# A change to a kernel

A Trainium2 kernel in Tile for eight cores. Each change is traced through the code before it is run; then its result is given, and at the end why.

## The inputs

From the reference program:

~~~python
kernel_name = 'mk_adj_resnorm_d2_adj_r2_282e44'
~~~

The reference program's inputs, by name, type and shape, before any split over the cores:

~~~text
x: bfloat16 [8, 1024, 128]
adj: bfloat16 [1024, 1024]
L0_gnn_W1: bfloat16 [128, 256]
L0_gnn_W2: bfloat16 [256, 512]
L0_gnn_W3: bfloat16 [512, 128]
L1_gnn_Wg0: bfloat16 [128, 128]
L1_gnn_bg0: bfloat16 [128]
L1_gnn_Wg1: bfloat16 [128, 128]
L1_gnn_bg1: bfloat16 [128]
L1_gnn_Wih: bfloat16 [4, 512, 128]
L1_gnn_Whh: bfloat16 [4, 512, 128]
L1_gnn_bih: bfloat16 [4, 512]
L1_gnn_bhh: bfloat16 [4, 512]
~~~

## The kernel

This version passes the check below.

~~~python
from contextlib import ExitStack
import concourse.bass as bass
import concourse.tile as tile
from concourse import mybir
from concourse.replica_groups import get_cc_xor_peer_info
ENG = mybir.EngineType
BF = mybir.dt.bfloat16
F32 = mybir.dt.float32
ACT = mybir.ActivationFunctionType
ALU = mybir.AluOpType
PSUM = bass.MemoryType.PSUM
P = 128
EPS = 1e-5
STREAMS = ((0, 384), (384, 768), (768, 1024))
GATES = (1, 0, 3, 2)
def input_shard_spec():
    return {"x": (("core_a", "core_b", "hbm"), None, None)}
def kernel(tc, ins, outs):
    nc = tc.nc
    out = outs[0]
    x, adj = ins["x"], ins["adj"]
    with (
        tc.tile_pool(name="const", bufs=1) as const,
        tc.tile_pool(name="work", bufs=2) as work,
        tc.tile_pool(name="cell", bufs=4) as cell,
    ):
        ones = const.tile([P, 512], BF, name="ones")
        nc.vector.memset(ones[:], 1.0)
        xs = const.tile([P, 8, P], BF, name="xs")
        nc.scalar.dma_start(out=xs[:], in_=x[0].rearrange("(t p) f -> p t f", p=P))
        w1 = const.tile([P, 256], BF, name="w1")
        nc.scalar.dma_start(out=w1[:], in_=ins["L0_gnn_W1"][:, :])
        at = const.tile([P, 8, 1024], BF, name="at")
        wt = const.tile([P, 8, 1024], BF, name="wt")
        for nt in range(8):
            nc.sync.dma_start_transpose(
                out=at[:, :, nt * P:(nt + 1) * P], in_=adj[nt * P:(nt + 1) * P, :]
            )
        w2 = const.tile([P, 2, 512], BF, name="w2")
        nc.sync.dma_start(out=w2[:], in_=ins["L0_gnn_W2"].rearrange("(k p) h -> p k h", p=P))
        w3 = const.tile([P, 4, P], BF, name="w3")
        nc.sync.dma_start(out=w3[:], in_=ins["L0_gnn_W3"].rearrange("(k p) h -> p k h", p=P))
        wg = []
        for l in range(2):
            t = const.tile([P, P], BF, name=f"wg{l}")
            nc.sync.dma_start(out=t[:], in_=ins[f"L1_gnn_Wg{l}"][:, :])
            wg.append(t)
        bg0 = const.tile([P, P], BF, name="bg0")
        nc.sync.dma_start(out=bg0[:], in_=ins["L1_gnn_bg0"].rearrange("(o h) -> o h", o=1).to_broadcast([P, P]))
        bg1_all = const.tile([P, P], BF, name="bg1_all")
        nc.sync.dma_start(out=bg1_all[:], in_=ins["L1_gnn_bg1"].rearrange("(o h) -> o h", o=1).to_broadcast([P, P]))
        wihT = const.tile([P, 1, 2048], BF, name="wihT")
        whhT = const.tile([P, 1, 1536], BF, name="whhT")
        nc.sync.dma_start_transpose(out=wihT[:], in_=ins["L1_gnn_Wih"].rearrange("s g h -> (s g) h"))
        nc.sync.dma_start_transpose(out=whhT[:], in_=ins["L1_gnn_Whh"][1:4].rearrange("s g h -> (s g) h"))
        bias = const.tile([P, 2048], BF, name="bias")
        nc.gpsimd.memset(bias[:], 0.0)
        nc.sync.dma_start(out=bias[0:1, :], in_=ins["L1_gnn_bih"].rearrange("(o s) g -> o (s g)", o=1))
        nc.sync.dma_start(out=bias[1:2, :], in_=ins["L1_gnn_bhh"].rearrange("(o s) g -> o (s g)", o=1))
        mhalf = const.tile([P, 8], F32, name="mhalf")
        nc.vector.memset(mhalf[:], -0.5)
        frac = const.tile([P, 1], BF, name="frac")
        nc.vector.memset(frac[:], 1.0 / P)
        ident = const.tile([P, P], BF, name="ident")
        nc.gpsimd.memset(ident[:], 1.0)
        nc.gpsimd.affine_select(
            out=ident[:], in_=ident[:], pattern=[[-1, P]], base=0, channel_multiplier=1,
            compare_op=ALU.is_equal, fill=0.0,
        )
        warm = work.tile([P, 1], BF, name="warm")
        nc.scalar.activation(warm[:], ones[:, 0:1], ACT.Sigmoid)
        early = const.tile([P, 2, 2, P], BF, name="early")
        late = const.tile([P, 3, 2, P], BF, name="late")
        mine = [early[:], late[:, 0], late[:, 1], late[:, 2]]
        every = [const.tile([P, 8, 2, 2, P], BF, name="every0")]
        every += [const.tile([P, 8, 2, P], BF, name=f"every{i}") for i in range(1, 4)]
        def centered(t, k, name):
            s = work.tile([P, k], F32, name="s" + name)
            for i in range(0, k, 2):
                nc.vector.tensor_reduce(
                    out=s[:, i:i + 2], in_=t[:, i:i + 2, :], axis=mybir.AxisListType.X, op=ALU.add, negate=True
                )
            nc.vector.tensor_scalar_mul(out=s[:], in0=s[:], scalar1=1.0 / P)
            c = const.tile([P, k, P], BF, name="c" + name)
            nc.gpsimd.tensor_tensor(
                out=c[:], in0=t[:], in1=s[:].rearrange("p (k o) -> p k o", o=1).to_broadcast([P, k, P]), op=ALU.add
            )
            return c
        yb = const.tile([P, 1024], BF, name="yb")
        sq = const.tile([P, 1024], BF, name="sq")
        u0 = const.tile([P, 8, P], BF, name="u0")
        rstd = const.tile([P, 8], F32, name="rstd")
        toss = const.tile([P, 2], F32, name="toss")
        h0T = const.tile([P, 1024], BF, name="h0T")
        u1 = const.tile([P, 8, P], BF, name="u1")
        x1T = const.tile([P, 1024], BF, name="x1T")
        epst = const.tile([P, 1], F32, name="epst")
        nc.vector.memset(epst[:], EPS)
        cmat = const.tile([P, P + 1], BF, name="cmat")
        nc.gpsimd.memset(cmat[:, P:], 1.0 / P)
        nc.gpsimd.tensor_scalar(out=cmat[:, :P], in0=ident[:], scalar1=1.0 / P, scalar2=None, op0=ALU.subtract)
        H = const.tile([P, 1024], BF, name="H")
        last = const.tile([P, 256], BF, name="last")
        psum = ExitStack()
        banks = psum.enter_context(tc.tile_pool(name="banks", bufs=8, space=PSUM))
        if True:
            free = [banks.tile([P, 512], F32, name="bank") for _ in range(8)]
            a2p = [[free.pop(0) for nh in range(2)] for c in range(2)]
            def mm():
                free.append(free.pop(0))
                return free[-1]
            def take():
                return free.pop(0)
            ps = mm()
            for i in range(8):
                nc.tensor.matmul(ps[:], lhsT=ones[:, :P], rhs=ones[:], start=True, stop=True)
            h1 = const.tile([P, 8, 256], BF, name="h1")
            def layer2(i):
                for nh in range(i // 4 + 1):
                    hi = min(i + 1, nh * 4 + 4)
                    for c in range(2):
                        nc.tensor.matmul(
                            a2p[c][nh][:, :hi * P - nh * 512], lhsT=h1[:, i, c * P:(c + 1) * P],
                            rhs=wt[:, i, nh * 512:hi * P], start=i == nh * 4, stop=i == 7, skip_group_check=True,
                        )
                    if nh == i // 4:
                        for mt in range(i):
                            for c in range(2):
                                nc.tensor.matmul(
                                    a2p[c][nh][:, i * P - nh * 512:(i + 1) * P - nh * 512],
                                    lhsT=h1[:, mt, c * P:(c + 1) * P], rhs=wt[:, mt, i * P:(i + 1) * P],
                                    start=False, stop=False, skip_group_check=True,
                                )
            manual = ExitStack()
            manual.enter_context(tc.manual_schedule(engines={ENG.PE, ENG.Activation, ENG.DVE, ENG.Pool, ENG.SP}))
            a1s = [None] * 8
            def layer1(nt):
                ns = slice(nt * P, (nt + 1) * P)
                nc.vector.tensor_tensor(out=wt[:, :, ns], in0=at[:, :, ns], in1=at[:, :, ns], op=ALU.mult)
                ps = mm()
                for mt in range(8):
                    nc.tensor.matmul(ps[:, :P], lhsT=xs[:, mt, :], rhs=wt[:, mt, ns], start=mt == 0, stop=mt == 7)
                a1s[nt] = work.tile([P, P], BF, name="a1")
                nc.scalar.activation(a1s[nt][:], ps[:, :P], ACT.Copy)
            def expand1(nt):
                ps = mm()
                nc.tensor.matmul(ps[:, :256], lhsT=a1s[nt][:], rhs=w1[:], start=True, stop=True)
                nc.scalar.activation(h1[:, nt, :], ps[:, :256], ACT.Relu)
            xT = const.tile([P, 512], BF, name="xT")
            xcT = const.tile([P, 512], BF, name="xcT")
            def turn():
                ps = mm()
                for mt in range(4):
                    nc.tensor.matmul(ps[:, mt * P:(mt + 1) * P], lhsT=xs[:, mt, :], rhs=ident[:], start=True, stop=True)
                nc.scalar.activation(xT[:], ps[:], ACT.Copy)
            def center():
                ps = mm()
                nc.tensor.matmul(ps[:], lhsT=cmat[:, :P], rhs=xT[:], start=True, stop=True)
                nc.scalar.activation(xcT[:], ps[:], ACT.Copy)
            for nt in range(8):
                layer1(nt)
                if nt == 0:
                    turn()
                if nt:
                    expand1(nt - 1)
                if nt == 1:
                    center()
                if nt > 1:
                    layer2(nt - 2)
            expand1(7)
            layer2(6)
            layer2(7)
            xc = centered(xs[:, 4:8, :], 4, "x")
            w3c = centered(w3, 4, "w")
            s3 = const.tile([P, 8, P], BF, name="s3")
            a2 = const.tile([P, 2, 1024], BF, name="a2")
            h2 = const.tile([P, 4, 1024], BF, name="h2")
            def evac_relu(eng, out, ps):
                if eng:
                    nc.vector.tensor_scalar_max(out=out, in0=ps, scalar1=0.0)
                else:
                    nc.scalar.activation(out, ps, ACT.Relu)
            def evac(eng, out, ps):
                if eng:
                    nc.vector.tensor_copy(out=out, in_=ps)
                else:
                    nc.scalar.activation(out, ps, ACT.Copy)
            def hidden(nh, hcs):
                ns = slice(nh * 512, nh * 512 + 512)
                for hc in hcs:
                    ps = mm()
                    for k in range(2):
                        nc.tensor.matmul(ps[:], lhsT=w2[:, k, hc * P:(hc + 1) * P], rhs=a2[:, k, ns], start=k == 0, stop=k == 1)
                    evac_relu(hc % 2, h2[:, hc, ns], ps[:])
            def support(nh):
                ps = mm()
                for q in range(4):
                    nt = nh * 4 + q
                    for k in range(4):
                        nc.tensor.matmul(
                            ps[:, q * P:(q + 1) * P], lhsT=h2[:, k, nt * P:(nt + 1) * P], rhs=w3c[:, k, :],
                            start=k == 0, stop=k == 3,
                        )
                evac(1 - nh, s3[:, nh * 4:nh * 4 + 4, :], ps[:].rearrange("p (a b) -> p a b", a=4))
            def aggregate(pt, lhs, w, lo, hi, mts, start=False):
                for mt in mts:
                    nc.tensor.matmul(
                        pt, lhsT=lhs[:, mt, :], rhs=w[:, mt, lo:hi], start=start and mt == 0, stop=mt == 7,
                        skip_group_check=True,
                    )
            for nh in range(2):
                for c in range(2):
                    evac(c, a2[:, c, nh * 512:nh * 512 + 512], a2p[c][nh][:])
            free += [t for pair in a2p for t in pair]
            hidden(0, range(4))
            hidden(1, range(4))
            support(0)
            support(1)
            nc.scalar.activation(toss[:, 0:1], s3[:, 4, 0:1], ACT.Sqrt, bias=epst[:], scale=0.0)
        yp = [None] * 4
        def third(nh, m0):
            for g in range(2):
                q = nh * 2 + g
                if m0 == 0:
                    yp[q] = mm()[:, :256]
                    for i in range(2 * nh):
                        nc.tensor.matmul(
                            yp[q][:, i * P:i * P + P], lhsT=xc[:, q * 2 + i - 4, :], rhs=ident[:], start=i == 0, stop=False,
                            skip_group_check=True,
                        )
                aggregate(yp[q], s3, wt, q * 256, q * 256 + 256, range(m0, m0 + 4), start=nh == 0)
        def squares(q):
            qs = slice(q * 256, q * 256 + 256)
            nc.scalar.activation(sq[:, qs], yp[q] if q > 1 else yb[:, qs], ACT.Square)
        def plain(eng, q):
            qs = slice(q * 256, q * 256 + 256)
            if q < 2:
                nc.vector.tensor_tensor(out=yb[:, qs], in0=yp[q], in1=xcT[:, qs], op=ALU.add)
            else:
                evac(eng, yb[:, qs], yp[q])
        def scale(nh):
            ts = slice(nh * 4, nh * 4 + 4)
            vp = mm()
            for q in range(4):
                lo = nh * 512 + q * P
                nc.tensor.matmul(vp[:, q:q + 1], lhsT=sq[:, lo:lo + P], rhs=frac[:], start=True, stop=True)
            nc.scalar.activation(rstd[:, ts], vp[:, :4], ACT.Sqrt, bias=epst[:])
            nc.vector.reciprocal(out=rstd[:, ts], in_=rstd[:, ts])
        def first_weights(nh):
            ps = mm()
            for q in range(4):
                lo = nh * 512 + q * P
                nc.tensor.matmul(ps[:, q * P:(q + 1) * P], lhsT=yb[:, lo:lo + P], rhs=wg[0][:], start=True, stop=True)
            for q in range(4):
                nt = nh * 4 + q
                nc.vector.scalar_tensor_tensor(
                    out=u0[:, nt, :], in0=ps[:, q * P:(q + 1) * P], scalar=rstd[:, nt:nt + 1], in1=bg0[:],
                    op0=ALU.mult, op1=ALU.add,
                )
        row = nc.dram_tensor("rstd_row", [1024], F32)
        rstd_all = const.tile([P, 1024], F32, name="rstd_all")
        def residual():
            nc.sync.dma_start(out=row[:].rearrange("(t p) -> p t", p=P), in_=rstd[:])
            nc.sync.dma_start(out=rstd_all[:], in_=row[:].rearrange("(o n) -> o n", o=1).to_broadcast([P, 1024]))
            nc.gpsimd.tensor_tensor(out=x1T[:], in0=yb[:], in1=rstd_all[:], op=ALU.mult)
        third(0, 0)
        third(0, 4)
        plain(1, 0)
        squares(0)
        plain(1, 1)
        squares(1)
        third(1, 0)
        scale(0)
        first_weights(0)
        third(1, 4)
        squares(2)
        squares(3)
        plain(0, 2)
        plain(1, 3)
        hp = [None] * 4
        def first(nh, m0, m1):
            for mt in range(m0, m1):
                for g in range(2):
                    q = nh * 2 + g
                    if mt == 0:
                        hp[q] = mm()[:, :256]
                    aggregate(hp[q], u0, at, q * 256, q * 256 + 256, (mt,), start=True)
        up = [None] * 4
        def rectify(nh):
            for g in range(2):
                q = nh * 2 + g
                evac_relu(g, h0T[:, q * 256:q * 256 + 256], hp[q])
        def second_weights(nh):
            for g in range(2):
                q = nh * 2 + g
                up[q] = mm()
                for i in range(2):
                    nt = q * 2 + i
                    nc.tensor.matmul(
                        up[q][:, i * P:i * P + P], lhsT=h0T[:, nt * P:(nt + 1) * P], rhs=wg[1][:], start=True, stop=True
                    )
                nc.vector.tensor_tensor(
                    out=u1[:, q * 2:q * 2 + 2, :], in0=up[q][:, :256].rearrange("p (a b) -> p a b", a=2),
                    in1=bg1_all[:].rearrange("p (o h) -> p o h", o=1).to_broadcast([P, 2, P]), op=ALU.add,
                )
        first(0, 0, 4)
        scale(1)
        first_weights(1)
        residual()
        nc.scalar.activation(toss[:, 1:2], rstd[:, 4:5], ACT.Sigmoid)
        first(1, 0, 4)
        first(0, 4, 8)
        rectify(0)
        first(1, 4, 7)
        second_weights(0)
        first(1, 7, 8)
        rectify(1)
        sp = [None] * 3
        def second(i, m0):
            lo, hi = STREAMS[i]
            if m0 == 0:
                sp[i] = take() if i == 2 else mm()
            aggregate(sp[i][:, :hi - lo], u1, at, lo, hi, range(m0, m0 + 4), start=m0 == 0)
        def settle(i, eng):
            lo, hi = STREAMS[i]
            evac_relu(eng, H[:, lo:hi], sp[i][:, :hi - lo])
        slots = [(1, 0, q * 256, 256, {}) for q in range(4)]
        for p in (2, 3, 4):
            parts = STREAMS if p > 2 else [(q * 256, q * 256 + 256) for q in range(4)]
            states = [{} for _ in parts]
            slots += [(p, t, lo // p, hi // p - lo // p, st) for t in range(p) for (lo, hi), st in zip(parts, states)]
        last_slot = len(slots) - 1
        gate = [None] * len(slots)
        held = [None] * len(slots)
        tmp = [{} for _ in slots]
        def columns(i):
            p, t, w0, nw, _ = slots[i]
            return H[:, p * w0 + t:p * w0 + t + p * (nw - 1) + 1:p]
        def biases(i, first=True):
            p, t, w0, nw, _ = slots[i]
            if p == 1:
                held[i] = pair = [take() for _ in range(2)]
                view = pair[0].rearrange("p (a b) -> p a b", a=2)
                gate[i] = ([None, view[:, 0, :], view[:, 1, :], pair[1][:, :256]], view)
            else:
                held[i] = [take()]
                view = held[i][0].rearrange("p (a b) -> p a b", a=4)[:, :, :nw]
                gate[i] = ([view[:, s, :] for s in range(4)], view[:, 0 if t else 1:3, :])
            if first:
                for s in (0, 1, 2, 3)[t == 0:]:
                    bias_of(i, s)
        def bias_of(i, s):
            p, t, w0, nw, _ = slots[i]
            col = (p - 1) * 512 + GATES[s] * P
            nc.tensor.matmul(
                gate[i][0][s], lhsT=bias[:, col:col + P], rhs=ones[:, :nw], start=s == (t == 0) or (p == 1 and s == 3),
                stop=False, skip_group_check=True,
            )
        def inputs(i):
            p, t, w0, nw, _ = slots[i]
            late = held[i] is None
            if late:
                biases(i, False)
            for s in (0, 1, 2, 3)[t == 0:]:
                if late:
                    bias_of(i, s)
                col = (p - 1) * 512 + GATES[s] * P
                nc.tensor.matmul(
                    gate[i][0][s], lhsT=wihT[:, 0, col:col + P], rhs=columns(i), start=False, stop=t == 0,
                    skip_group_check=True,
                )
        def carried(i):
            p, t, w0, nw, st = slots[i]
            if t:
                for s in range(4):
                    col = (p - 2) * 512 + GATES[s] * P
                    nc.tensor.matmul(
                        gate[i][0][s], lhsT=whhT[:, 0, col:col + P], rhs=st["h"], start=False, stop=True,
                        skip_group_check=True,
                    )
        PARTED = 3
        def gates(i, before=None):
            p, t, w0, nw, _ = slots[i]
            sg = tmp[i]["sg"] = cell.tile([P, 3, 256], BF, name="sg")
            gg = tmp[i]["gg"] = cell.tile([P, 256], BF, name="gg")
            first = 0 if t else 1
            most = 2 if p >= PARTED else 3
            nc.scalar.activation(sg[:, first:most, :nw], gate[i][1][:, :most - first, :], ACT.Sigmoid)
            if before is not None:
                squash(before)
            nc.scalar.activation(gg[:, :nw], gate[i][0][3], ACT.Tanh)
            if most == 3:
                free.extend(held[i])
        def output_gate(i):
            p, t, w0, nw, _ = slots[i]
            if p >= PARTED:
                nc.scalar.activation(tmp[i]["sg"][:, 2, :nw], gate[i][0][2], ACT.Sigmoid)
                free.extend(held[i])
        def products(i):
            p, t, w0, nw, st = slots[i]
            sg, gg = tmp[i]["sg"], tmp[i]["gg"]
            c = tmp[i]["c"] = cell.tile([P, 256], BF, name="c")
            if t:
                fc = tmp[i]["fc"] = cell.tile([P, 256], BF, name="fc")
                ig = tmp[i]["ig"] = cell.tile([P, 256], BF, name="ig")
                nc.vector.tensor_tensor(out=fc[:, :nw], in0=sg[:, 0, :nw], in1=st["c"], op=ALU.mult)
                nc.vector.tensor_tensor(out=ig[:, :nw], in0=sg[:, 1, :nw], in1=gg[:, :nw], op=ALU.mult)
            else:
                nc.vector.tensor_tensor(out=c[:, :nw], in0=sg[:, 1, :nw], in1=gg[:, :nw], op=ALU.mult)
            st["c"] = c[:, :nw]
        def total(i):
            p, t, w0, nw, st = slots[i]
            if t:
                fc, ig = tmp[i]["fc"], tmp[i]["ig"]
                nc.vector.tensor_tensor(out=tmp[i]["c"][:, :nw], in0=fc[:, :nw], in1=ig[:, :nw], op=ALU.add)
        def squash(i):
            nw = slots[i][3]
            tmp[i]["tc"] = cell.tile([P, 256], BF, name="tc_")
            nc.scalar.activation(tmp[i]["tc"][:, :nw], tmp[i]["c"][:, :nw], ACT.Tanh)
        def output(i):
            p, t, w0, nw, st = slots[i]
            if t < p - 1:
                h = cell.tile([P, 256], BF, name="h")
                st["h"] = dst = h[:, :nw]
            else:
                dst = last[:, w0:w0 + nw] if p == 4 else columns(i)
            nc.vector.tensor_tensor(out=dst, in0=tmp[i]["sg"][:, 2, :nw], in1=tmp[i]["tc"][:, :nw], op=ALU.mult)
        zs, msq, fin, mvs = [None] * 3, [None] * 3, [None] * 6, [None] * 6
        def group(t, g):
            v = t[:].rearrange("p (a j q) -> p a q j", a=2, q=4)
            return v[:, :, 2, :] if g == 2 else v[:, g, 0:2, :]
        def quads(t, half):
            return t[:, half * 512:half * 512 + 512].rearrange("p (j q) -> p q j", q=4)
        def add_first(g):
            zs[g] = z = cell.tile([P, 2, 2, P], BF, name="z")
            nc.gpsimd.tensor_tensor(out=z[:, 0], in0=group(H, g), in1=group(x1T, g), op=ALU.add)
        def square_first(g):
            z = zs[g]
            nc.gpsimd.tensor_tensor(out=z[:, 1], in0=z[:, 0], in1=z[:, 0], op=ALU.mult)
        PARTS = ((0, 0), (96, 0), (160, 32))
        def spans(g):
            return [(w, 96) for w, _ in PARTS] if g == 2 else [(0, P), (P, P)]
        def rows_first(g):
            z = zs[g][:, 0].rearrange("p b c -> p (b c)")
            fin[g] = take()
            for r, (w, k) in enumerate(spans(g)):
                nc.tensor.matmul(
                    fin[g][:k, r * (P + 1):(r + 1) * (P + 1)], lhsT=z[:, w:w + k], rhs=cmat[:], start=True, stop=True
                )
        def squares_first(g):
            z = zs[g][:, 1].rearrange("p b c -> p (b c)")
            msq[g] = take() if g == 2 else fin[g][:, 500:]
            for r, (w, k) in enumerate(spans(g)):
                nc.tensor.matmul(
                    msq[g][:k, r:r + 1], lhsT=z[:, w:w + k], rhs=cmat[:, P:], start=True, stop=True
                )
        def row_view(g):
            return fin[g][:, :3 * (P + 1)].rearrange("p (r c) -> p r c", r=3)
        def variance_first(g):
            mvs[g] = cell.tile([P, 4], F32, name="mv")
            k, n = (96, 3) if g == 2 else (P, 2)
            mv, mean = mvs[g][:k, :n], row_view(g)[:k, :n, P]
            nc.vector.tensor_copy(out=mv, in_=mean)
            yield
            nc.vector.tensor_tensor(out=mv, in0=mv, in1=mean, op=ALU.mult)
            yield
            nc.vector.scalar_tensor_tensor(
                out=mv, in0=msq[g][:k, :n], scalar=EPS, in1=mv, op0=ALU.add, op1=ALU.subtract
            )
            yield
        def power(i, k):
            mv = mvs[i][:P if i < 2 else 96, :k]
            nc.gpsimd.tensor_tensor(out=mv, in0=mv, in1=mhalf[:P if i < 2 else 96, :k], op=ALU.pow)
        def scale_first(g, r):
            nc.vector.tensor_scalar_mul(out=early[:, g, r], in0=row_view(g)[:, r, :P], scalar1=mvs[g][:, r:r + 1])
            if r:
                free.append(fin[g])
        def scale_third(last_part):
            if last_part:
                nc.scalar.activation(late[:96, 2, 0, :], row_view(2)[:96, 2, :P], ACT.Copy, scale=mvs[2][:96, 2:3])
            else:
                nc.vector.tensor_tensor(
                    out=late[:96, 0:2, 0, :], in0=row_view(2)[:96, 0:2, :P],
                    in1=mvs[2][:96, :2].rearrange("p (a o) -> p a o", o=1).to_broadcast([96, 2, P]), op=ALU.mult,
                )
        def prepare(k):
            fin[3 + k] = take()
            nc.vector.memset(fin[3 + k][:96, P:P + 1], (P * EPS) ** 0.5)
        def rows_last(k):
            w, ps = PARTS[k][0], fin[3 + k]
            nc.tensor.matmul(ps[:96, :P], lhsT=x1T[:, 4 * w + 3:4 * (w + 96):4], rhs=cmat[:, :P], start=True, stop=False)
            nc.tensor.matmul(ps[:96, :P], lhsT=last[:, w:w + 96], rhs=cmat[:, :P], start=False, stop=True)
        def variance_last(k):
            mvs[3 + k] = cell.tile([P, 4], F32, name="mv")
            sq = cell.tile([P, P + 1], BF, name="sq")
            nc.scalar.activation(
                sq[:96], fin[3 + k][:96, :P + 1], ACT.Square, scale=P ** -0.5, accum_out=mvs[3 + k][:96, 0:1]
            )
        def scale_last(k):
            nc.vector.tensor_scalar_mul(out=late[:96, k, 1, :], in0=fin[3 + k][:96, :P], scalar1=mvs[3 + k][:96, 0:1])
        def late_piece(k, lo, hi):
            w = PARTS[k][0]
            to = out.rearrange("r (w q) f -> w r q f", q=4)[w + lo:w + hi, :, 2:4]
            return late[lo:hi, k], every[1 + k][lo:hi], to
        def early_piece(half):
            return early[:, half], every[0][:, :, half], early_out[half]
        early_out = [out[:, h * 512:h * 512 + 512].rearrange("r (w q) f -> w r q f", q=4)[:, :, 0:2] for h in range(2)]
        PIECES = [early_piece(0), early_piece(1), late_piece(0, 0, 48), late_piece(0, 48, 96),
                  late_piece(1, 0, 48), late_piece(1, 48, 96), late_piece(2, 32, 96)]
        LOCAL = len(PIECES)
        def keep_early():
            nc.sync.dma_start(out=out[0].rearrange("(h w q) f -> w h q f", h=2, q=4)[:, :, 0:2], in_=early[:])
        def keep_late():
            nc.sync.dma_start(
                out=out[0, :768].rearrange("(k w q) f -> w k q f", k=2, q=4)[:, :, 2:4], in_=late[:96, 0:2]
            )
        def fetch(n):
            _, there, to = PIECES[n]
            cc.wait_inc(cc.sems[n], 80, acquire=[there[:, 1:8]])
            nc.sync.dma_start(out=to[:, 1:8], in_=there[:, 1:8])
        def send(pieces, engines=(ENG.Pool,), then=None):
            for arm in tc.SwitchCoreId(list(engines)):
                rk = arm.logical % 8
                if rk == 0:
                    if 0 in pieces:
                        cc.wait_entry_barrier(synchronizes=[t[:] for t in every])
                    if then:
                        then()
                    continue
                peer = get_cc_xor_peer_info(arm.logical, rk, node_id_4=arm.node_id_4)
                for n in pieces:
                    here, there, _ = PIECES[n]
                    cc.remote_dma(
                        there[:, rk], here, remote_sem=cc.sems[n], pid=peer.peer_pid,
                        routing_id=peer.peer_routing_id, dma_engine_mask=peer.peer_dma_mask, local_sem=cc.sems[LOCAL],
                    )
                if len(PIECES) - 1 in pieces:
                    cc.wait_inc(
                        cc.sems[LOCAL], len(PIECES) * bin(peer.peer_dma_mask).count("1"),
                        acquire_for_writing=[early[:], late[:]], block_collective=True,
                    )
        def fetch_late():
            for n in (2, 3, 4, 5, 6):
                fetch(n)
            nc.sync.dma_start(out=PIECES[6][2][:, 0], in_=PIECES[6][0])
        biases(0)
        second(0, 0)
        second_weights(1)
        second(1, 0)
        second(0, 4)
        settle(0, 1)
        second(1, 4)
        settle(1, 0)
        inputs(0)
        inputs(1)
        inputs(2)
        second(2, 0)
        second(2, 4)
        v = [variance_first(g) for g in range(3)]
        final = ExitStack()
        order = [0, 1, 2, 4, 3, 5, 6, 8, 7] + list(range(9, len(slots)))
        sooner = {10: [12, 13, 14], 11: [15], 12: [16, 17], 19: [21, 22, 23], 20: [24], 21: [25, 26]}
        behind = {1: [4], 2: [3], 4: [5], 3: [6, 8], 5: [9], 6: [7], 8: [10], 7: [11],
                  10: [12], 11: [13], 12: [14], 13: [15], 14: [16, 17], 15: [18], 16: [19], 17: [20],
                  19: [21], 20: [22], 21: [23], 22: [24], 23: [25, 26], 24: [27], 25: [28], 26: [29], 27: [30], 28: [31],
                  29: [32]}
        first = ()
        between = ()
        ready = set()
        def carry(i):
            if i not in ready:
                ready.add(i)
                carried(i)
        for n, i in enumerate(order):
            carry(i)
            gates(i, order[n - 1] if i in between else None)
            products(i)
            if i == 31:
                next(v[2])
                power(2, 3)
            if i == last_slot:
                rows_last(0)
            vs = {24: v[0], 26: v[1], 30: v[2]}.get(i)
            if i:
                if i not in between:
                    squash(order[n - 1])
                output_gate(i)
                if i == last_slot:
                    variance_last(0)
                    power(3, 1)
                if vs:
                    next(vs)
                if i in first:
                    total(i)
                output(order[n - 1])
                if vs and i < 30:
                    next(vs)
            if i not in first:
                total(i)
            if i == 1:
                settle(2, 1)
                free.extend(sp[2:])
            if i == 30:
                next(vs)
                carry(order[n + 1])
                squares_first(2)
            elif vs:
                next(vs)
            if i in (26, 28):
                scale_first((i - 26) // 2, 0)
                scale_first((i - 26) // 2, 1)
            if i in (30, 31):
                prepare(i - 30)
                if i == 31:
                    prepare(2)
            if i in behind:
                carry(order[n + 1])
            for j in sooner.get(i, ()):
                biases(j)
            for j in behind.get(i, ()):
                inputs(j)
            if i == 20:
                cc = final.enter_context(
                    tc.collective(replica_groups=[list(range(8))], shared_outs=[t[:] for t in every], sems=8)
                )
                add_first(0)
                square_first(0)
            if i == 21:
                add_first(1)
                square_first(1)
            if i == 23:
                rows_first(0)
                squares_first(0)
            if i == 24:
                power(0, 2)
                rows_first(1)
            if i == 25:
                squares_first(1)
            if i == 26:
                power(1, 2)
            if i == 26:
                send([0], (ENG.Pool, ENG.SP), lambda: fetch(0))
                add_first(2)
            if i == 27:
                square_first(2)
            if i == 28:
                keep_early()
                send([1], (ENG.Pool, ENG.SP), lambda: fetch(1))
            if i == 29:
                rows_first(2)
            if i == 32:
                rows_last(1)
        squash(last_slot)
        variance_last(1)
        power(4, 1)
        scale_third(False)
        output(last_slot)
        rows_last(2)
        scale_third(True)
        scale_last(0)
        send([2, 3])
        variance_last(2)
        power(5, 1)
        scale_last(1)
        keep_late()
        send([4, 5])
        scale_last(2)
        send([6], (ENG.Pool, ENG.SP), fetch_late)
        final.close()
        manual.close()
        psum.close()
~~~

## The check

Each version is built for the chip and then run in the instruction-level simulator with its race detector on. The run must end, and the outputs must be finite and agree with the reference within bounds. A version can fail by a data race, a semaphore race, a deadlock, NaN or inf, wrong values, a read of memory that it has not written, or a refusal by the build. The simulator fills memory that was never written with NaN and refuses most reads of bytes that still belong to an earlier tile. Tile gives a tile its slot at its first write; tiles of one tag take their slots in the order in which the code first writes them, while other ready work may be reordered; a deadlock over slots is found when the kernel is built. The race detector takes semaphore waits and drains, with what follows from them, as order. Queue order serves between TensorE's matmuls and transposes, except in the row-tile case below; on another engine it does not order a compute instruction's write after an earlier compute instruction's read, whatever the distance. It also counts as data races, when nothing orders them, two engines on one PSUM bank and 32-partition quadrant, reads included; two matmuls from different row tiles of one tiling mode into one bank and quadrant; and two Pool instructions in which different Q7 cores both read or both write the same 16 partitions, the cores being counted from each operand's start partition. A wait on an engine's compute instruction covers its earlier compute instructions. Most reads of SBUF or PSUM bytes last written under another tensor's name are refused, padding included.

## Change 1, to the kernel above

~~~diff
--- before.py
+++ after.py
@@ -471,10 +471,12 @@
         def power(i, k):
             mv = mvs[i][:P if i < 2 else 96, :k]
             nc.gpsimd.tensor_tensor(out=mv, in0=mv, in1=mhalf[:P if i < 2 else 96, :k], op=ALU.pow)
-        def scale_first(g, r):
-            nc.vector.tensor_scalar_mul(out=early[:, g, r], in0=row_view(g)[:, r, :P], scalar1=mvs[g][:, r:r + 1])
-            if r:
-                free.append(fin[g])
+        def scale_first(g):
+            nc.vector.tensor_tensor(
+                out=early[:, g], in0=row_view(g)[:, 0:2, :P],
+                in1=mvs[g][:, :2].rearrange("p (a o) -> p a o", o=1).to_broadcast([P, 2, P]), op=ALU.mult,
+            )
+            free.append(fin[g])
         def scale_third(last_part):
             if last_part:
                 nc.scalar.activation(late[:96, 2, 0, :], row_view(2)[:96, 2, :P], ACT.Copy, scale=mvs[2][:96, 2:3])
@@ -562,7 +564,7 @@
         sooner = {10: [12, 13, 14], 11: [15], 12: [16, 17], 19: [21, 22, 23], 20: [24], 21: [25, 26]}
         behind = {1: [4], 2: [3], 4: [5], 3: [6, 8], 5: [9], 6: [7], 8: [10], 7: [11],
                   10: [12], 11: [13], 12: [14], 13: [15], 14: [16, 17], 15: [18], 16: [19], 17: [20],
-                  19: [21], 20: [22], 21: [23], 22: [24], 23: [25, 26], 24: [27], 25: [28], 26: [29], 27: [30], 28: [31],
+                  19: [21], 20: [22], 21: [23], 22: [24], 23: [25, 26], 24: [27], 25: [28], 27: [29, 30], 28: [31],
                   29: [32]}
         first = ()
         between = ()
@@ -575,6 +577,8 @@
             carry(i)
             gates(i, order[n - 1] if i in between else None)
             products(i)
+            if i == 27:
+                scale_first(0)
             if i == 31:
                 next(v[2])
                 power(2, 3)
@@ -606,9 +610,8 @@
                 squares_first(2)
             elif vs:
                 next(vs)
-            if i in (26, 28):
-                scale_first((i - 26) // 2, 0)
-                scale_first((i - 26) // 2, 1)
+            if i == 28:
+                scale_first(1)
             if i in (30, 31):
                 prepare(i - 30)
                 if i == 31:
@@ -639,8 +642,9 @@
             if i == 26:
                 power(1, 2)
             if i == 26:
+                add_first(2)
+            if i == 27:
                 send([0], (ENG.Pool, ENG.SP), lambda: fetch(0))
-                add_first(2)
             if i == 27:
                 square_first(2)
             if i == 28:
~~~

### Trace

1. Hunks in order.
 (a) `scale_first(g, r)`, two `tensor_scalar_mul` per group, becomes `scale_first(g)`, one `tensor_tensor` over both rows. It touches `early`, the `fin[g]` bank, `mvs[g]`, and `free.append(fin[g])`.
 (b) In `behind`, the entry `26: [29]` goes and `27: [30]` becomes `27: [29, 30]`. It touches `take()`, `gate[29]`, `held[29]` and the point of `carry(27)`.
 (c) `scale_first(0)` moves to iteration 27, after `products(27)`.
 (d) The end-of-iteration calls shrink to `scale_first(1)` at 28.
 (e) `add_first(2)` stays at 26, and `send([0])` with `fetch(0)` moves to 27, before `square_first(2)`.

2. Operands of (a). `early` is [128,2,2,128] BF16, so `early[:, g]` is [128,2,128]. `row_view(g)` views columns 0..386 of `fin[g]` as three rows of 129, and `[:, 0:2, :P]` gives [128,2,128], columns 0..127 and 129..256. `mvs[g][:, :2]` broadcasts to [128,2,128] with a zero step. Shapes agree. One input is in PSUM and one in SBUF, which respects the Trainium skill's PSUM page: a VectorE instruction may take at most one tensor input from PSUM. Output goes to SBUF, so the 4-byte PSUM write rule is not involved. The build should accept it.

3. Are all bytes read there written? For g<2, `spans(g)` is `[(0, P), (P, P)]`, so `rows_first` writes columns 0..128 and 129..257 on 128 partitions. The third row of the view is excluded by `0:2`. `mvs[g][:, :2]` is written by `variance_first` with n=2 and rewritten by `power(g, 2)`. The value is the same product row × per-partition scale, r indexing column r of `mvs` as before. Nothing unwritten is read.

4. Is `power(0,2)` emitted before `scale_first(0)`? Slots: p=1 has 0..3, p=2 has 4..11, p=3 has 12..20, p=4 has 21..32. At i=24 `v[0]` is advanced three times (copy, mult, subtract), then `power(0, 2)` follows at 24. `scale_first(0)` comes at 27. For g=1: `squares_first(1)` at 25, `v[1]` advanced three times at 26, `power(1, 2)` at the end of 26, `scale_first(1)` at 28. Producers come first in both cases, and Tile puts the Pool-to-DVE waits on `mvs`.

5. Could the later release of `fin[0]` empty `free`? Count the list by hand, starting at 8 before `biases(0)`.
 - `biases(0)` → 6, `inputs(1)` → 4, `inputs(2)` → 2, `second(2,0)` → 1.
 - i=0: 3. i=1: 5, then `sp[2]` 6, `inputs(4)` 5. i=2: 7 → 5. i=4: 5. i=3: 7 → 5. i=5, 6, 8, 7 each end at 5. i=9: 6.
 - i=10: 7, three `sooner` → 4. i=11: 5 → 4. i=12: 5 → 3. i=13: 4. i=14: 5. i=15: 6 → 5. i=16, 17: 5. i=18: 6. i=19: 7 → 4. i=20: 5 → 4. i=21: 5 → 3. i=22: 4.
 - i=23: 5, `rows_first(0)` → 4. i=24: 5, `inputs(27)` 4, `rows_first(1)` 3. i=25: 4, `inputs(28)` 3.
 - i=26: `output_gate` 4; now no release and no take, so 4.
 - i=27: `scale_first(0)` 5, `output_gate(27)` 6, `inputs(29)` and `inputs(30)` → 4.
 - i=28: 5, `scale_first(1)` 6, `inputs(31)` 5. i=29: 6, `inputs(32)` 5, `rows_first(2)` 4. i=30: 5, `squares_first(2)` 4, `prepare(0)` 3. i=31: 4, then two prepares → 2.
 The minimum is 1, early on and unchanged; `free.pop(0)` never meets an empty list.

6. The bank rotation after 27 does not differ. May a bank be handed out while a reader is still unemitted? `free.append(fin[g])` stands after the new `tensor_tensor`, and `msq[0] = fin[0][:, 500:]` was last read at 24. Later writers are the same tile object, so the WAR edge and the bank-level PE-against-DVE ordering are traced by Tile. The stale `has_written` bits are cleared by the next user's first matmul: `rows_first(2)` takes `fin[0]`'s bank and `rows_last(1)` writes `fin[1]`'s, both with `start=True`. That closes it.

7. Removing 26 from `behind` also removes `carry(order[n + 1])` at 26, which emitted `carried(27)`. Is it lost? The loop top calls `carry(i)`; 27 is not in `ready`, so `carried(27)` is emitted there, before `gates(27)`. It needs `st["h"]` of slot 24, set by `output(24)` at i=25, and `gate[27]`, set by `inputs(27)` at 24. Both exist.

8. Does slot 29 still get inputs in time? At i=27 `carry(28)` runs first (h of slot 25 from `output(25)` at 26), then `inputs(29)`: `held[29]` is None, so `biases(29, False)` takes a bank and `bias_of` precedes each input matmul. `carry(29)` comes at the end of 28, using h of slot 26 from `output(26)` at 27. `gates(29)` is at 29. `inputs(30)` still precedes `carry(30)` at the end of 29, whose h comes from `output(27)` at 28. No accumulation matmul precedes its group's start. `columns(29)` reads `H`, last written by `output(20)` at 21, so the same data is seen.

9. Does `send([0])` at 27 see finished data? `early[:, 0]` is written by `scale_first(0)` just after `products(27)`; the send is at the end of 27. It had to move together with the scale, and it did. `send([1])` at 28 follows `scale_first(1)`, and `keep_early()` at 28 follows both writes of `early`. How `remote_dma` waits on its source is not printed, but the source AP `early[:, half]` is passed in the unchanged form.

10. Could the queue order now form a cycle? On SP, `fetch(0)` at 27 still precedes `keep_early()` and `fetch(1)` at 28; on rank 0 it waits only for sends of piece 0, which the other cores issue at 27 with no dependence on rank 0's later SP work. On Pool the order is power(1), add_first(2), send([0]), square_first(2), send([1]). `add_first(2)` needs `H` and `x1T`, both complete by 21. Everything waited for stands earlier in program order, and `sems[0]` keeps its 80 and its senders.

11. Rank 0's `wait_entry_barrier` still precedes its first `fetch`, since piece 0 stays the first send. `square_first(2)` reads z after `add_first(2)`, with a compute-free switch between; same-core Pool partitions line up from partition 0, and the RAW wait is Tile's.

12. Slot pools: `mv` is first written at 24, 26, 30, 32, after the loop, and so on, with four slots. The fifth `mv` reuses the first, whose last reader is `scale_first(0)` at 27, long before. `z` has three tiles in four slots. `sg`, `gg` and `c` are unaffected.

13. Weighing: no fault met. The riskiest new access is the merged DVE read of `fin[0]` at 27 with the bank released afterwards; the line `free.append(fin[g])` after the instruction closes it, and the loop-top `carry(i)` closes the removed `behind` entry. The residual doubt is the unseen collective code around the moved send. The forecast is a pass.

Verdict before the run: it passes the check (chance of passing: 93 in 100).

### Result

The version passed the check.

## Why change 1 passed

A near version read memory that it had not written, or went out of bounds:

~~~text
concourse.bass_interp.WorkerFailure: Worker process crashed during simulation: 2 (exit code 1), 3 (exit code 1), 4 (exit code 1), 5 (exit code 1), 6 (exit code 1), 7 (exit code 1), 8 (exit code 1)
Worker 2 raised RuntimeError: Attempt to read data for sbuf tensor early_148 (id: 24) accessed memory that's partially uninitialized
(The other workers' errors are in this exception's `raised`, and on stderr.)
~~~

From that version to this one:

~~~diff
--- before.py
+++ after.py
@@ -472,8 +472,10 @@
             mv = mvs[i][:P if i < 2 else 96, :k]
             nc.gpsimd.tensor_tensor(out=mv, in0=mv, in1=mhalf[:P if i < 2 else 96, :k], op=ALU.pow)
-        def scale_first(g, r):
-            nc.vector.tensor_scalar_mul(out=early[:, g, r], in0=row_view(g)[:, r, :P], scalar1=mvs[g][:, r:r + 1])
-            if r:
-                free.append(fin[g])
+        def scale_first(g):
+            nc.vector.tensor_tensor(
+                out=early[:, g], in0=row_view(g)[:, 0:2, :P],
+                in1=mvs[g][:, :2].rearrange("p (a o) -> p a o", o=1).to_broadcast([P, 2, P]), op=ALU.mult,
+            )
+            free.append(fin[g])
         def scale_third(last_part):
             if last_part:
@@ -563,5 +565,5 @@
         behind = {1: [4], 2: [3], 4: [5], 3: [6, 8], 5: [9], 6: [7], 8: [10], 7: [11],
                   10: [12], 11: [13], 12: [14], 13: [15], 14: [16, 17], 15: [18], 16: [19], 17: [20],
-                  19: [21], 20: [22], 21: [23], 22: [24], 23: [25, 26], 24: [27], 25: [28], 26: [29], 27: [30], 28: [31],
+                  19: [21], 20: [22], 21: [23], 22: [24], 23: [25, 26], 24: [27], 25: [28], 27: [29, 30], 28: [31],
                   29: [32]}
         first = ()
@@ -576,4 +578,6 @@
             gates(i, order[n - 1] if i in between else None)
             products(i)
+            if i == 27:
+                scale_first(0)
             if i == 31:
                 next(v[2])
@@ -607,6 +611,6 @@
             elif vs:
                 next(vs)
-            if i in (26, 27, 28, 29):
-                scale_first((i - 26) // 2, i % 2)
+            if i == 28:
+                scale_first(1)
             if i in (30, 31):
                 prepare(i - 30)
@@ -639,6 +643,7 @@
                 power(1, 2)
             if i == 26:
+                add_first(2)
+            if i == 27:
                 send([0], (ENG.Pool, ENG.SP), lambda: fetch(0))
-                add_first(2)
             if i == 27:
                 square_first(2)
~~~

The easiest place to break is sending `early[:, 0]` before both its rows exist. `early_piece(0)` passes the whole half `early[:, half]`, so one send reads rows 0 and 1.

Here `if i == 27: scale_first(0)` stands right after `products(i)`. Its single `tensor_tensor` writes all of `early[:, 0]`, and `send([0]` comes at the end of the same trip. `scale_first(1)` at 28 likewise precedes `keep_early()` and `send([1]`.

The near version spread four row writes over trips with `if i in (26, 27, 28, 29): scale_first((i - 26) // 2, i % 2)`, so row 1 of half 0 was written at 27. Its `send([0]` stood at 26, when only row 0 was written. The message fits: "early_148 ... partially uninitialized". Workers 2 to 8 fail and worker 1 is not listed. Likely that is rank 0, whose arm ends in `continue` before any `remote_dma`.

Half 1 had the same fault there: row 1 at 29, `keep_early()` and `send([1]` at 28.

The rule, from the code and the message, is that a read is traced to writes already emitted; a later write cannot supply it. The unchanged kernel was safe because both rows were written at 26 and at 28.

The moved `inputs(29)` and the dropped carry hold too: `carry(i)` at the loop top emits `carried(27)`.

On a chip. No chip run of this version is shown, and a pass in the simulator leaves that open.

The trace in hindsight. The forecast was right, for the right cause. Step 9 decided it: `early[:, 0]` is written after `products(27)` and sent at the end of 27, and "It had to move together with the scale, and it did." Steps 3 and 4 supply the operands.

Recounted, the bank list in step 5 holds: 6, 4, 2, 1 before the loop, 4 at the end of 27, 5 after 28, 2 after 31, minimum 1.

Step 9 rested in part on the unprinted `remote_dma`; the near run shows that unwritten source bytes are refused. The pass settles step 13's doubt about the moved send, in the simulator.

To carry over. When the writes of a buffer are merged or spread over loop trips, list for each send the whole slice it reads and check that every part is written by an instruction emitted before that send.
